# A change to a kernel

A Trainium2 kernel in Tile. Each change is traced through the code before it is run; then its result is given, and at the end why.

## The inputs

The reference program's inputs, by name, type and shape:

~~~text
L0_attn_x: float32 [2, 1024, 512]
L0_attn_Wqkv: float32 [512, 384]
L0_attn_bqkv: float32 [384]
L0_attn_Wo: float32 [128, 512]
L0_attn_bo: float32 [512]
L0_ffn_gate_qweight: int32 [64, 1376]
L0_ffn_gate_scales: float32 [4, 1376]
L0_ffn_gate_qzeros: int32 [4, 172]
L0_ffn_gate_g_idx: int32 [512]
L0_ffn_up_qweight: int32 [64, 1376]
L0_ffn_up_scales: float32 [4, 1376]
L0_ffn_up_qzeros: int32 [4, 172]
L0_ffn_up_g_idx: int32 [512]
L0_ffn_down_qweight: int32 [172, 512]
L0_ffn_down_scales: float32 [10, 512]
L0_ffn_down_qzeros: int32 [10, 64]
L0_ffn_down_g_idx: int32 [1376]
~~~

## The kernel

This version passes the check below. Parts that the changes do not touch are left out, as marked.

~~~python
import math
from contextlib import ExitStack
import concourse.bass as bass
import concourse.tile as tile
from concourse import mybir
from concourse.masks import make_identity
from concourse._compat import with_exitstack
F32 = mybir.dt.float32
F16 = mybir.dt.float16
BF16 = mybir.dt.bfloat16
I32 = mybir.dt.int32
AF = mybir.ActivationFunctionType
ALU = mybir.AluOpType
AX = mybir.AxisListType
PSUM = bass.MemoryType.PSUM
P = 128
PACK = 8
BITS = 4
MAXQ = 15
EPS = 1e-5
CB = 512
@with_exitstack
# ... lines 23 to 25 left out
):
    nc = tc.nc
    B, S, H = x.shape
    D = wo.shape[0]
    INTER = g_qw.shape[1]
    NTOK = B * S
    TB = 512
    NB = NTOK // TB
    TPB = TB // P
    KC = H // P
    FC = (INTER + P - 1) // P
    NCB = (INTER + CB - 1) // CB
    FPB = CB // P
    QT = S // P
    BPS = S // TB
    ISD = 1.0 / math.sqrt(D)
    def fw(fc):
        return min(P, INTER - fc * P)
    of = out.flatten_outer_dims()
    const = ctx.enter_context(tc.tile_pool(name="g_const", bufs=1))
    xnp = ctx.enter_context(tc.tile_pool(name="g_xnp", bufs=2))
    small = ctx.enter_context(tc.tile_pool(name="g_small", bufs=4))
    ps_mm = ctx.enter_context(tc.tile_pool(name="g_ps_mm", bufs=2, space=PSUM))
    ps_acc = ctx.enter_context(tc.tile_pool(name="g_ps_acc", bufs=2, space=PSUM))
    ps_tr = ctx.enter_context(tc.tile_pool(name="g_ps_tr", bufs=2, space=PSUM))
    wg = {}
    wu = {}
    for n in range(NCB):
        w = min(CB, INTER - n * CB)
        for kc in range(KC):
            wg[kc, n] = const.tile([P, w], F32, tag=f"wg{kc}_{n}", name=f"wg{kc}_{n}")
            wu[kc, n] = const.tile([P, w], F32, tag=f"wu{kc}_{n}", name=f"wu{kc}_{n}")
    wd = [const.tile([P, H], F32, tag=f"wd{fc}", name=f"wd{fc}") for fc in range(FC)]
    hG = [
        const.tile([P, min(4, FC - 4 * g), TB], F32, tag=f"hG{g}", name=f"hG{g}") for g in range((FC + 3) // 4)
    ]
    hT = [hG[fc // 4][:, fc % 4, :] for fc in range(FC)]
    wqkv_sb = const.tile([P, KC, 3 * D], F32, tag="wqkv", name="wqkv_sb")
    wo_sb = const.tile([P, H], F32, tag="wo", name="wo_sb")
    bo_sb = const.tile([P, H], F32, tag="bo", name="bo_sb")
    bqk_sb = const.tile([P, 2], F32, tag="bqk", name="bqk_sb")
    bv_sb = const.tile([P, D], F32, tag="bv", name="bv_sb")
    def norm_t(blk):
        mv = small.tile([P, TPB, 2], F32, tag="mv", name=f"mv_{blk}")
        for i in range(TPB):
            st = small.tile([P, 6], F32, tag="st", name=f"st_{blk}_{i}")
            nc.vector.bn_stats(st, xt[blk * TPB + i])
            nc.vector.bn_aggr(mv[:, i, :], st)
        ve = small.tile([P, TPB], F32, tag="ve", name=f"ve_{blk}")
        nc.vector.tensor_scalar(ve, mv[:, :, 1], EPS, None, ALU.add)
        sd = small.tile([P, TPB], F32, tag="sd", name=f"sd_{blk}")
        nc.scalar.activation(sd, ve, AF.Sqrt)
        r0 = small.tile([P, TPB], F32, tag="r0", name=f"r0_{blk}")
        nc.vector.reciprocal(r0, sd)
        t = small.tile([P, TPB], F32, tag="t", name=f"t_{blk}")
        nc.vector.tensor_mul(t, r0, r0)
        nc.vector.tensor_mul(t, t, ve)
        nc.vector.tensor_scalar(t, t, -0.5, 1.5, ALU.mult, ALU.add)
        r = small.tile([P, TPB], F32, tag="r", name=f"r_{blk}")
        nc.vector.tensor_mul(r, r0, t)
        xnT = xnp.tile([P, KC, TB], F32, tag="xnT", name=f"xnT_{blk}")
        for i in range(TPB):
            xn = xnp.tile([P, H], F32, tag="xn", name=f"xn_{blk}_{i}")
            nc.vector.tensor_scalar(
                xn, xt[blk * TPB + i], mv[:, i, 0:1], r[:, i : i + 1], ALU.subtract, ALU.mult
            )
            pt = ps_tr.tile([P, KC, P], F32, tag="tr", name=f"pt_{blk}_{i}")
            for kc in range(KC):
                nc.tensor.transpose(pt[:, kc, :], xn[:, kc * P : (kc + 1) * P], ident)
            nc.vector.tensor_copy(xnT[:, :, i * P : (i + 1) * P], pt)
        return xnT
    def gate_up(blk, xnT, dq=None):
        for fc in range(FC):
            w = fw(fc)
            n, c = fc // FPB, (fc % FPB) * P
            gu = ps_mm.tile([P, 2 * TB], F32, tag="mm", name=f"gu_{blk}_{fc}")
            for half, wt in ((0, wg), (1, wu)):
                for kc in range(KC):
# ... lines 104 to 109 left out
                    )
                if dq is not None:
                    dq(fc, half)
            sg = xnp.tile([P, TB], F32, tag="sg", name=f"sg_{blk}_{fc}")
            nc.scalar.activation(sg[:w], gu[:w, 0:TB], AF.Silu)
            nc.vector.tensor_mul(hT[fc][:w], sg[:w], gu[:w, TB : 2 * TB])
    def down(blk, store):
        for i in range(TPB):
            t = blk * TPB + i
            po = ps_acc.tile([P, H], F32, tag="acc", name=f"po_{blk}_{i}")
            for fc in range(FC):
# ... lines 121 to 127 left out
                )
            nc.vector.scalar_tensor_tensor(xt[t], po, 0.5, xt[t], ALU.mult, ALU.add)
            if store:
                nc.sync.dma_start(of[t * P : (t + 1) * P, :], xt[t])
    GW = {"g": (0, g_sc, g_qz, g_idx), "u": (32, u_sc, u_qz, u_idx), "d": (64, d_sc, d_qz, d_idx)}
    NG = {k: v[1].shape[0] for k, v in GW.items()}
    NP = 64 + NG["d"]
    with tc.tile_pool(name="g_dqc", bufs=1) as dqc, tc.tile_pool(name="g_dqp", bufs=2) as dqp:
        s_all = dqc.tile([NP, INTER], F32, tag="s_all", name="s_all")
        z_all = dqc.tile([NP, INTER], BF16, tag="z_all", name="z_all")
        oh = dqc.tile([NP, INTER], F32, tag="oh", name="oh")
        ohb = dqc.tile([NP, INTER], BF16, tag="ohb", name="ohb")
        sh = dqc.tile([P, 1], I32, tag="sh", name="sh")
        with tc.tile_pool(name="g_prep", bufs=1) as prep:
            qz = prep.tile([NP, INTER // PACK], I32, tag="qz", name="qz")
            idx = prep.tile([NP, INTER], I32, tag="idx", name="idx")
            neg = prep.tile([NP, INTER], F32, tag="neg", name="neg")
            gno = prep.tile([NP, 1], I32, tag="gno", name="gno")
            gnf = prep.tile([NP, 1], F32, tag="gnf", name="gnf")
            ng = prep.tile([NP, 1], F32, tag="ng", name="ng")
            ng1 = prep.tile([NP, 1], F32, tag="ng1", name="ng1")
            nc.vector.memset(idx, 0)
            nc.vector.memset(qz, 0)
            nc.gpsimd.memset(s_all, 0.0)
            nc.gpsimd.memset(gno, -1)
            nc.gpsimd.memset(ng, float(NG["g"]))
            nc.gpsimd.memset(ng[64:NP], float(NG["d"]))
            for p0, sc, zz, ix in GW.values():
                G, K = sc.shape[0], ix.shape[0]
                nc.sync.dma_start(idx[p0 : p0 + G, :K], ix.partition_broadcast(G))
                nc.sync.dma_start(qz[p0 : p0 + G, : zz.shape[1]], zz)
                nc.sync.dma_start(s_all[p0 : p0 + G, : sc.shape[1]], sc)
                nc.gpsimd.iota(gno[p0 : p0 + G], pattern=[[0, 1]], base=0, channel_multiplier=1)
            nc.vector.tensor_copy(gnf, gno)
            nc.vector.tensor_scalar(ng1, ng, -1.0, None, ALU.add)
            nc.gpsimd.iota(sh, pattern=[[0, 1]], base=0, channel_multiplier=1)
            nc.vector.tensor_scalar(sh, sh, PACK - 1, 2, ALU.bitwise_and, ALU.logical_shift_left)
            nc.vector.tensor_scalar(neg, idx, 0.0, ng, ALU.is_lt, ALU.mult)
            nc.vector.tensor_tensor(oh, idx, neg, ALU.add)
            nc.vector.tensor_scalar(oh, oh, 0.0, ng1, ALU.max, ALU.min)
            nc.vector.tensor_scalar(oh, oh, gnf, None, ALU.is_equal)
            nc.vector.tensor_copy(ohb, oh)
            zi = idx.rearrange("g (c j) -> g c j", j=PACK)
            for j in range(PACK):
                nc.vector.tensor_scalar(
                    zi[:, :, j], qz, BITS * j, MAXQ, ALU.logical_shift_right, ALU.bitwise_and
                )
            nc.vector.tensor_scalar(z_all, idx, 1.0, None, ALU.add)
        qws = {"g": g_qw, "u": u_qw, "d": d_qw}
        def dequant(which, kc, c0, dest):
# ... lines 178 to 183 left out
            raw = dqp.tile([P, CB], I32, tag="raw", name=f"raw_{nm}", bufs=2)
# ... lines 185 to 190 left out
            q = dqp.tile([P, CB], I32, tag="q", name=f"q_{nm}", bufs=1)
# ... lines 192 to 194 left out
            ps = ps_tr.tile([P, CB], F32, tag="tr", name=f"ps_{nm}")
            pz = ps_acc.tile([P, CB], F32, tag="acc", name=f"pz_{nm}")
# ... lines 197 to 203 left out
            qd = dqp.tile([P, CB], F32, tag="qd", name=f"qd_{nm}", bufs=1)
            nc.vector.tensor_tensor(qd[:rows, :w], q[:rows, :w], pz[:rows, :w], ALU.subtract)
            nc.vector.tensor_tensor(dest[:rows], qd[:rows, :w], ps[:rows, :w], ALU.mult)
        def col_block(n):
            return [
                lambda which=which, kc=kc, wt=wt: dequant(which, kc, n * CB, wt[kc, n])
                for which, wt in (("g", wg), ("u", wu))
                for kc in range(KC)
            ]
# ... lines 213 to 221 left out
        for fc in range(FC):
            slots.setdefault(2 * fc + 1, []).append(lambda fc=fc: dequant("d", fc, 0, wd[fc]))
        def dq_slot(fc, half):
            for work in slots.get(2 * fc + half, []):
                work()
        gate_up(0, xnT, dq_slot)
        nc.sync.dma_start(wqkv_sb, wqkv.rearrange("(kc p) f -> p kc f", p=P))
        nc.sync.dma_start(wo_sb, wo)
        nc.sync.dma_start(bo_sb, bo.partition_broadcast(P))
        nc.sync.dma_start(bv_sb, bqkv[2 * D : 3 * D].partition_broadcast(P))
        nc.sync.dma_start(bqk_sb, bqkv[0 : 2 * D].rearrange("(t p) -> p t", p=P))
    att_x = {}
    for blk in range(NB):
        if blk:
            gate_up(blk, xnT)
        if blk + 1 < NB:
            xnT = norm_t(blk + 1)
        else:
            for j in range(BPS):
                att_x[j] = norm_t(j)
        down(blk, False)
    with tc.tile_pool(name="g_att", bufs=1) as att, tc.tile_pool(name="g_attp", bufs=2) as attp:
        for b in range(B):
            b0 = b * BPS
            qT, kT, v = [], [], []
            for j in range(BPS):
                xa = att_x[b0 + j]
                for nm, col, dst in (("q", 0, qT), ("k", 1, kT)):
                    pq = ps_acc.tile([P, TB], F32, tag="acc", name=f"p{nm}_{b}_{j}")
# ... lines 251 to 258 left out
                    tt = att.tile([P, TB], F32, tag=f"{nm}{j}", name=f"{nm}T_{b}_{j}")
                    nc.vector.tensor_scalar(tt, pq, bqk_sb[:, col : col + 1], None, ALU.add)
                    dst.append(tt)
                pv = ps_acc.tile([P, TPB, D], F32, tag="acc", name=f"pv_{b}_{j}")
# ... lines 263 to 271 left out
                vt = att.tile([P, TPB, D], F32, tag=f"v{j}", name=f"v_{b}_{j}")
                for i in range(TPB):
                    nc.vector.tensor_tensor(vt[:, i, :], pv[:, i, :], bv_sb, ALU.add)
                v.append(vt)
            def scores(i):
                sc = ps_mm.tile([P, S], F32, tag="mm", name=f"sc_{b}_{i}")
                j, c = i // TPB, (i % TPB) * P
                for h in range(BPS):
                    nc.tensor.matmul(
                        sc[:, h * TB : (h + 1) * TB], qT[j][:, c : c + P], kT[h], start=True, stop=True
                    )
                mx = small.tile([P, 1], F32, tag="mx", name=f"mx_{b}_{i}")
                nc.vector.tensor_reduce(mx, sc, AX.X, ALU.max)
                nmx = small.tile([P, 1], F32, tag="nmx", name=f"nmx_{b}_{i}")
                nc.vector.tensor_scalar(nmx, mx, -ISD, None, ALU.mult)
                pr = attp.tile([P, S], F32, tag="pr", name=f"pr_{b}_{i}")
                sm = small.tile([P, 1], F32, tag="sm", name=f"sm_{b}_{i}")
                nc.scalar.activation(pr, sc, AF.Exp, bias=nmx, scale=ISD, accum_out=sm)
                rs = small.tile([P, 1], F32, tag="rs", name=f"rs_{b}_{i}", bufs=QT)
                nc.vector.reciprocal(rs, sm)
                xi = xt[b * QT + i]
                nc.gpsimd.tensor_tensor(xi, xi, bo_sb, ALU.add)
                return pr, rs
            def probs_t(i, pr):
                c = (i % TPB) * P
                for g in range(QT // 4):
                    pt = ps_tr.tile([P, 4, P], F32, tag="tr", name=f"ppt_{b}_{i}_{g}")
                    for kk in range(4):
                        kt = 4 * g + kk
                        nc.tensor.transpose(pt[:, kk, :], pr[:, kt * P : (kt + 1) * P], ident)
                    if g % 2:
                        nc.scalar.copy(hG[g][:, :, c : c + P], pt)
                    else:
                        nc.vector.tensor_copy(hG[g][:, :, c : c + P], pt)
            def attend(j, rss):
                po = ps_acc.tile([P, TB], F32, tag="acc", name=f"pav_{b}_{j}")
# ... lines 308 to 315 left out
                oT = attp.tile([P, TB], F32, tag="oT", name=f"oT_{b}_{j}")
                nc.vector.tensor_copy(oT, po)
                for i in range(TPB):
                    t = b * QT + j * TPB + i
                    pw = ps_acc.tile([P, H], F32, tag="acc", name=f"pw_{b}_{j}_{i}")
                    nc.tensor.matmul(pw, oT[:, i * P : (i + 1) * P], wo_sb, start=True, stop=True)
                    nc.vector.scalar_tensor_tensor(xt[t], pw, rss[i], xt[t], ALU.mult, ALU.add)
            state = {}
            for i in range(QT + 1):
                if i < QT:
                    state[i] = scores(i)
                if i == 2:
                    if b + 1 < B:
                        for j in range(BPS):
                            att_x[b0 + BPS + j] = norm_t(b0 + BPS + j)
                    else:
                        xnT = norm_t(0)
                if i > 0:
# ... lines 334 to 341 left out
SMIN, SMAX = 2.0**-14, 2.0**-6
XS = 2.0**10
HS = 2.0
QS = 2.0**4
WS = 2.0**10
OS = 2.0**-24
LNP = 14 * math.log(2.0)
class Fast:
    def __init__(self, tc, ins, out):
# ... lines 351 to 354 left out
        self.B, self.S, self.H = self.x.shape
# ... lines 356 to 358 left out
        self.KC = self.H // P
        self.FC = (self.INTER + P - 1) // P
        self.GD = self.d_sc.shape[0]
        self.NU = self.NTOK // 512
        self.blocks = [(0, 128), (128, 128), (256, 256), (512, 512), (1024, self.INTER - 1024)]
    def fw(self, fc):
        return min(P, self.INTER - fc * P)
    def load_x(self, p):
        xf = self.x.flatten_outer_dims()
        self.nc.sync.dma_start(
            self.xp[p], xf[2 * p * P : 2 * (p + 1) * P, :].rearrange("(t p) c -> p t c", p=P)
        )
    def before(self, const, ctx, dram):
        nc, tc = self.nc, self.tc
        KC, FC, H, INTER, GD = self.KC, self.FC, self.H, self.INTER, self.GD
        FCP = FC * P
        xf = self.x.flatten_outer_dims()
        pre = ctx.enter_context(tc.tile_pool(name="pre", bufs=1, side="right"))
        pps = ctx.enter_context(tc.tile_pool(name="pre_ps", bufs=1, space=PSUM))
        self.xp = [const.tile([P, 2, H], F32, tag=f"x{i}", name=f"x{i}") for i in range(self.NTOK // P // 2)]
        self.xt = [self.xp[i // 2][:, i % 2, :] for i in range(self.NTOK // P)]
        for i in range(4):
            eng = nc.sync if i % 2 == 0 else nc.scalar
            eng.dma_start(self.xt[i], xf[i * P : (i + 1) * P, :])
        NP = 64 + GD
        self.gw = {"g": (0, KC), "u": (32, KC), "d": (64, GD)}
        s_all = pre.tile([64, FCP], F32, name="s_all")
        qz = pre.tile([NP, INTER // PACK], I32, name="qz")
        nc.gpsimd.memset(qz, 0)
        nc.gpsimd.memset(s_all[:, INTER:FCP], 1.0)
        for k, z in (("g", self.g_qz), ("u", self.u_qz), ("d", self.d_qz)):
            p0, G = self.gw[k]
            nc.gpsimd.dma_start(qz[p0 : p0 + G, : z.shape[1]], z)
        raw0 = self.load_raw([("g", 0, 0), ("u", 0, 0)], self.blocks[0][1], pre, all_kc=True)
        for k, s in (("g", self.g_sc), ("u", self.u_sc)):
            p0, G = self.gw[k]
            nc.scalar.dma_start(s_all[p0 : p0 + G, :INTER], s)
        ga = pre.tile([P, 2, KC], I32, name="ga")
        gd = pre.tile([32, INTER // 32], I32, name="gd")
        nsc = INTER * KC // P
        nsd = GD * H // P
        sc = pre.tile([P, 3, nsc], F32, name="sc")
        nc.vector.memset(sc[:, 2, :], SMAX)
        flat = lambda s, p: s.rearrange("g c -> (g c)").rearrange("(p j) -> p j", p=p)
        nc.gpsimd.dma_start(ga[:, 0, :], self.g_idx.rearrange("(p j) -> p j", p=P))
        nc.gpsimd.dma_start(ga[:, 1, :], self.u_idx.rearrange("(p j) -> p j", p=P))
        nc.gpsimd.dma_start(gd, self.d_idx.rearrange("(p j) -> p j", p=32))
        nc.scalar.dma_start(sc[:, 0, :], flat(self.g_sc, P))
        nc.scalar.dma_start(sc[:, 1, :], flat(self.u_sc, P))
        nc.scalar.dma_start(sc[:, 2, 0:nsd], flat(self.d_sc, P))
        nr = (GD - 1) * H // P
        sa = pre.tile([P, nr], F32, name="sa")
        sb = pre.tile([P, nr], F32, name="sb")
        nc.scalar.dma_start(sa, flat(self.d_sc[0 : GD - 1, :], P))
        nc.scalar.dma_start(sb, flat(self.d_sc[1:GD, :], P))
        self.ident = const.tile([P, P], F32, tag="ident", name="ident")
        make_identity(nc, self.ident)
        self.sh = const.tile([P, 1], I32, tag="sh", name="sh")
        nc.gpsimd.iota(self.sh, pattern=[[0, 1]], base=0, channel_multiplier=1)
        nc.vector.tensor_scalar(self.sh, self.sh, PACK - 1, 2, ALU.bitwise_and, ALU.logical_shift_left)
        self.sel = const.tile([NP, GD, P], BF16, tag="sel", name="sel")
        for p0, G in self.gw.values():
            nc.scalar.copy(
                self.sel[p0 : p0 + G, 0:G, :],
                self.ident[p0 : p0 + G, p0 : p0 + G].unsqueeze(2).to_broadcast([G, G, P]),
            )
        self.z_all = const.tile([NP, INTER], BF16, tag="z_all", name="z_all")
        zi = pre.tile([NP, INTER // PACK, PACK], I32, name="zi")
        for j in range(PACK):
            nc.vector.tensor_scalar(zi[:, :, j], qz, BITS * j, MAXQ, ALU.logical_shift_right, ALU.bitwise_and)
        nc.vector.tensor_scalar(self.z_all, zi.rearrange("g c j -> g (c j)"), 1.0, None, ALU.add)
        self.small, self.f2, self.h2 = pre, pre, pre
        self.xT0 = const.tile([P, 2 * KC, 512], F16, tag="xT0", name="xT0")
        self.norm_t(0, "f0", self.xT0, first=True)
        ea = pre.tile([P, 2, KC], I32, name="ea")
        ed = pre.tile([32, INTER // 32], I32, name="ed")
        nc.gpsimd.iota(ea, pattern=[[0, 2], [1, KC]], base=0, channel_multiplier=KC)
        nc.gpsimd.iota(ed, pattern=[[1, INTER // 32]], base=0, channel_multiplier=INTER // 32)
        nc.vector.tensor_scalar(ea, ea, 7, None, ALU.logical_shift_right)
        nc.vector.tensor_scalar(ed, ed, 7, None, ALU.logical_shift_right)
        bad = pre.tile([P, 4], F32, name="bad")
        nea = pre.tile([P, 2, KC], F32, name="nea")
        ned = pre.tile([32, INTER // 32], F32, name="ned")
# ... lines 442 to 446 left out
        sq = pre.tile([P, 3 * nsc], F32, name="sq")
        scf = sc.rearrange("p a j -> p (a j)")
        nc.vector.tensor_tensor(sq, scf, scf, ALU.mult)
        lim = pre.tile([P, 2], F32, name="lim")
        nc.vector.tensor_reduce(lim[:, 0:1], sq, AX.X, ALU.min)
        nc.vector.tensor_reduce(lim[:, 1:2], sq, AX.X, ALU.max)
        nc.vector.tensor_scalar(bad[:, 2:3], lim[:, 0:1], SMIN * SMIN, None, ALU.is_lt)
        nc.vector.tensor_scalar(bad[:, 3:4], lim[:, 1:2], SMAX * SMAX, None, ALU.is_gt)
        b1 = pre.tile([P, 1], F32, name="b1")
        nc.vector.tensor_reduce(b1, bad, AX.X, ALU.max)
        ones = pre.tile([P, 1], F32, name="ones")
        nc.gpsimd.memset(ones, 1.0)
        pf = pps.tile([1, 1], F32, name="pf")
        nc.tensor.matmul(pf, b1, ones, start=True, stop=True)
        self.flag = const.tile([1, 1], I32, tag="flag", name="flag")
        nc.vector.tensor_copy(self.flag, pf)
        pst = [pps.tile([P, FC, KC], F32, name=f"pst{h}") for h in range(2)]
# ... lines 464 to 470 left out
        sT = pre.tile([P, 2, FC, KC], F32, name="sT")
        for h in range(2):
            nc.vector.tensor_copy(sT[:, h], pst[h])
        self.rho = const.tile([P, 2, FC, KC - 1], F32, tag="rho", name="rho")
        nc.vector.reciprocal(self.rho, sT[:, :, :, 1:KC])
        nc.vector.tensor_tensor(self.rho, self.rho, sT[:, :, :, 0 : KC - 1], ALU.mult)
        self.sF = const.tile([P, 2, FC], F32, tag="sF", name="sF")
        nc.vector.tensor_scalar(self.sF[:, 0, :], sT[:, 0, :, KC - 1], 1.0 / XS, None, ALU.mult)
        nc.vector.tensor_scalar(self.sF[:, 1, :], sT[:, 1, :, KC - 1], HS / XS, None, ALU.mult)
        w = self.blocks[0][1]
        self.iw = {}
        for kc in range(KC):
            self.iw[kc, 0] = const.tile([P, 2, w], F16, tag=f"iw{kc}_0", name=f"iw{kc}_0")
# ... lines 484 to 486 left out
        self.rd_d = dram.tile([P, nr], F32, name="rd_d")
        nc.scalar.dma_start(self.rd_d, sa)
    def norm_t(self, u, tag, xT, first=False):
        nc = self.nc
        mv = self.small.tile([P, 4, 2], F32, tag="mv", name=f"mv_{tag}")
        for i in range(4):
            st = self.small.tile([P, 6], F32, tag="st", name=f"st_{tag}_{i}", bufs=2)
            nc.vector.bn_stats(st, self.xt[4 * u + i])
            nc.vector.bn_aggr(mv[:, i, :], st)
        ve = self.small.tile([P, 4], F32, tag="ve", name=f"ve_{tag}")
        nc.vector.tensor_scalar(ve, mv[:, :, 1], EPS, None, ALU.add)
        y = self.small.tile([P, 4], F32, tag="y", name=f"y_{tag}")
        yi = self.small.tile([P, 4], I32, tag="yi", name=f"yi_{tag}")
        t = self.small.tile([P, 4], F32, tag="t", name=f"t_{tag}")
        nc.vector.tensor_scalar(yi, ve.bitcast(I32), 1, None, ALU.logical_shift_right)
        nc.vector.tensor_scalar(y.bitcast(I32), yi, -1.0, float(0x5F3759DF), ALU.mult, ALU.add)
        for n in range(3):
            nc.vector.tensor_tensor(t, y, y, ALU.mult)
            nc.vector.tensor_tensor(t, t, ve, ALU.mult)
            nc.vector.tensor_scalar(t, t, -0.5, 1.5, ALU.mult, ALU.add)
            nc.vector.scalar_tensor_tensor(y, y, XS if n == 2 else 1.0, t, ALU.mult, ALU.mult)
        for i in range(4):
            kw = dict(bufs=4) if first else {}
            xn = self.f2.tile([P, self.H], F32, tag="f2", name=f"xn_{tag}_{i}", **kw)
            nc.vector.tensor_scalar(
                xn, self.xt[4 * u + i], mv[:, i, 0:1], y[:, i : i + 1], ALU.subtract, ALU.mult
            )
            hl = self.h2.tile([P, 2, self.H], F16, tag="h2", name=f"hl_{tag}_{i}", **kw)
            nc.scalar.copy(hl[:, 0, :], xn)
            lo = nc.vector if first and i % 2 else nc.gpsimd
            lo.tensor_tensor(hl[:, 1, :], xn, hl[:, 0, :], ALU.subtract)
            nc.sync.dma_start(
                xT[:, :, i * P : (i + 1) * P], hl.rearrange("p a c -> p (a c)"), transpose=True
            )
    def load_raw(self, parts, w, pool, all_kc=False):
        nc = self.nc
        nm = "_".join(f"{k}{kc}_{c0}" for k, kc, c0 in parts)
        nk = self.KC if all_kc else 1
        if all_kc:
            raw = pool.tile([P, nk, 2, w], I32, tag="raw0", name=f"raw_{nm}")
        else:
            raw = pool.tile([P, 2, CB], I32, tag="raw", name=f"raw_{nm}", bufs=3)
        for j, (k, kc, c0) in enumerate(parts):
# ... lines 530 to 532 left out
            for n in range(nk):
# ... lines 534 to 537 left out
                )
                nc.sync.dma_start(raw[:, n, j] if all_kc else raw[:rows, j, :w], src)
        return raw
    def unpack(self, parts, w, raw, dest, pool, ps, **kw):
# ... lines 542 to 546 left out
        q = pool.tile([P, 2, CB if kw else w], I32, tag="q", name=f"q_{nm}", bufs=2)
        pz = [
            ps.tile([P, CB], F32, tag="gu", name=f"pz{j}_{nm}", bufs=4) for j in range(n)
# ... lines 550 to 565 left out
    def after(self, ctx):
        nc, tc = self.nc, self.tc
        KC, FC, H, INTER, GD, D = self.KC, self.FC, self.H, self.INTER, self.GD, self.D
        base = ctx.enter_context(tc.tile_pool(name="base", bufs=1))
        self.small = ctx.enter_context(tc.tile_pool(name="small", bufs=2))
        self.f2 = ctx.enter_context(tc.tile_pool(name="f2", bufs=5))
        self.h2 = ctx.enter_context(tc.tile_pool(name="h2", bufs=5))
        self.f4 = ctx.enter_context(tc.tile_pool(name="f4", bufs=2))
        self.xTp = ctx.enter_context(tc.tile_pool(name="xTp", bufs=2))
        self.qkp = ctx.enter_context(tc.tile_pool(name="qkp", bufs=3))
        self.ps = ctx.enter_context(tc.tile_pool(name="ps", bufs=2, space=PSUM))
        NU = self.NU
        self.rd = base.tile([P, GD - 1, H], F32, tag="rd", name="rd")
        self.sd9 = base.tile([P, H], F32, tag="sd9", name="sd9")
        for n, (c0, w) in enumerate(self.blocks):
            for kc in range(KC):
                if n:
                    self.iw[kc, n] = base.tile([P, 2, w], F16, tag=f"iw{kc}_{n}", name=f"iw{kc}_{n}")
        self.iwd2 = [
            base.tile([P, min(2, FC - f), H], F16, tag=f"iwd{f}", name=f"iwd{f}") for f in range(0, FC, 2)
        ]
        self.iwd = [self.iwd2[fc // 2][:, fc % 2, :] for fc in range(FC)]
        self.wq = base.tile([P, 2, KC, 3 * D], F16, tag="wq", name="wq")
        self.woh = base.tile([P, 2, H], F16, tag="woh", name="woh")
        self.bo_sb = base.tile([P, H], F32, tag="bo", name="bo_sb")
        self.bqk = base.tile([P, 2], F32, tag="bqk", name="bqk")
        self.bv = base.tile([P, D], F32, tag="bv", name="bv")
        self.scl = base.tile([P, 1], F32, tag="scl", name="scl")
        self.gam = base.tile([P, 1], F32, tag="gam", name="gam")
        xT = {("f", 0): self.xT0}
        def norm(k, u):
            t = self.xTp.tile([P, 2 * KC, 512], F16, tag="xT", name=f"xT_{k}{u}")
            self.norm_t(u, f"{k}{u}", t)
            xT[k, u] = t
        rd_row = self.rd_d.rearrange("p j -> (p j)")
        def load_rd(g):
            nc.sync.dma_start(self.rd[:, g, :], rd_row[g * H : (g + 1) * H].partition_broadcast(P))
        with tc.tile_pool(name="dq", bufs=1, side="right") as dq:
            def dq_parts(parts, w, dest):
                self.unpack(parts, w, self.load_raw(parts, w, dq), dest, dq, self.ps, cb=1)
            def dq_block(n):
                c0, w = self.blocks[n]
                for kc in range(KC):
                    dq_parts([("g", kc, c0), ("u", kc, c0)], w, self.iw[kc, n])
            def dq_down(f):
                dq_parts([("d", fc, 0) for fc in range(f, min(f + 2, FC))], H, self.iwd2[f // 2])
# ... lines 612 to 614 left out
            def hook0(fc):
                if fc % 2 == 0 and fc + 2 < FC:
                    dq_down(fc + 2)
                if fc < GD - 2:
                    load_rd(fc + 1)
                if fc in (0, 1, 4):
                    dq_block({0: 2, 1: 3, 4: 4}[fc])
                if fc == 2:
                    self.load_x(2)
                    self.load_x(3)
                    nc.sync.dma_start(self.sd9, self.d_sc[GD - 1, :].partition_broadcast(P))
                    nc.vector.tensor_scalar(self.sd9, self.sd9, 0.5 / HS, None, ALU.mult)
                if fc == 5:
                    norm("f", 1)
            self.ffn(0, xT["f", 0], "a", hook0)
        with tc.tile_pool(name="wp", bufs=1, side="right") as wp:
            def hook1(fc):
                if fc == 0:
                    self.load_x(4)
                    self.load_x(5)
                if fc == 2:
                    self.weights(wp)
                if fc == 5:
                    norm("f", 2)
            self.ffn(1, xT["f", 1], "a", hook1)
        with tc.tile_pool(name="att", bufs=2, side="right") as self.att:
            def hook2(fc):
                if fc == 0:
                    self.load_x(6)
                    self.load_x(7)
                if fc == 1:
                    norm("a", 0)
                if fc == 4:
                    self.qkv(0, xT["a", 0])
                    norm("f", 3)
            self.ffn(2, xT["f", 2], "a", hook2)
            def hook3(fc):
                if fc == 1:
                    norm("a", 1)
                if fc == 5:
                    self.qkv(1, xT["a", 1])
                if fc == 6:
                    norm("a", 2)
            self.ffn(3, xT["f", 3], "a", hook3)
            S, A = self.scores, self.attend
            S(0, 0)
            norm("a", 3)
            S(0, 1)
            self.qkv(2, xT["a", 2])
            A(0, 0)
            S(0, 2)
            A(0, 1)
            S(0, 3)
            self.qkv(3, xT["a", 3])
            norm("s", 0)
            A(0, 2)
            S(1, 0)
            A(0, 3)
            S(1, 1)
            norm("s", 1)
            A(1, 0)
            S(1, 2)
            A(1, 1)
            S(1, 3)
            A(1, 2)
            def hook4(fc):
                if fc == 0:
                    A(1, 3)
                if fc == 5:
                    norm("s", 2)
            self.ffn(0, xT["s", 0], "b", hook4)
        for u in range(1, NU):
            self.ffn(u, xT["s", u], "b", lambda fc: norm("s", u + 1) if fc == 5 and 2 <= u + 1 < NU and ("s", u + 1) not in xT else None)
    def ffn(self, u, xT, ph, hook):
        nc = self.nc
        KC, FC, H, GD = self.KC, self.FC, self.H, self.GD
        pd = []
        for p in range(2):
            pd.append(self.ps.tile([P, 2, H], F32, tag="d", name=f"pd_{ph}{u}_{p}"))
        for fc in range(FC):
            w = self.fw(fc)
            n = next(i for i, (c0, cw) in enumerate(self.blocks) if c0 <= fc * P < c0 + cw)
            c = fc * P - self.blocks[n][0]
            nm = f"{ph}{u}_{fc}"
            gu = [self.ps.tile([P, 512], F32, tag="gu", name=f"gu{h}_{nm}", bufs=4) for h in range(2)]
            for kc in range(KC):
                for h in range(2):
                    for part in range(2):
                        nc.tensor.matmul(
                            gu[h][:w],
                            self.iw[kc, n][:, h, c : c + w],
                            xT[:, part * KC + kc, :],
                            start=(kc == 0 and part == 0),
                            stop=(part == 1),
                            skip_group_check=True,
                        )
                    if kc < KC - 1:
                        r = self.rho[:w, h, fc, kc : kc + 1]
                        if h == 0 or kc == 0:
                            nc.scalar.mul(gu[h][:w], gu[h][:w], r)
                        else:
                            nc.vector.tensor_scalar(gu[h][:w], gu[h][:w], r, None, ALU.mult)
            sg = self.f2.tile([P, 512], F32, tag="f2", name=f"sg_{nm}")
            nc.scalar.activation(sg[:w], gu[0][:w], AF.Silu, scale=self.sF[:w, 0, fc : fc + 1])
# ... lines 719 to 721 left out
            hh = self.h2.tile([P, 2, 512], F16, tag="h2", name=f"hh_{nm}")
            nc.scalar.copy(hh[:w, 0, :], sg[:w])
            nc.gpsimd.tensor_tensor(hh[:w, 1, :], sg[:w], hh[:w, 0, :], ALU.subtract)
            for p in range(2):
                for t in range(2):
                    for part in range(2):
                        nc.tensor.matmul(
                            pd[p][:, t, :],
                            hh[:w, part, (2 * p + t) * P : (2 * p + t + 1) * P],
                            self.iwd[fc][:w],
                            start=(fc == 0 and part == 0),
                            stop=(part == 1),
                            skip_group_check=True,
                        )
                if fc < GD - 1:
                    nc.vector.tensor_tensor(
                        pd[p], pd[p], self.rd[:, fc, :].unsqueeze(1).to_broadcast([P, 2, H]), ALU.mult
                    )
            if hook is not None:
                hook(fc)
        of = self.out.flatten_outer_dims()
        for p in range(2):
            y = self.f4.tile([P, 2, H], F32, tag="f4", name=f"y_{ph}{u}_{p}")
            nc.vector.tensor_tensor(y, pd[p], self.sd9.unsqueeze(1).to_broadcast([P, 2, H]), ALU.mult)
            xp = self.xp[2 * u + p]
            nc.gpsimd.tensor_tensor(xp, xp, y, ALU.add)
            if ph == "b":
                r0 = (4 * u + 2 * p) * P
                nc.sync.dma_start(of[r0 : r0 + 2 * P, :].rearrange("(t p) c -> p t c", p=P), xp)
    def weights(self, wp):
        nc, tc = self.nc, self.tc
        KC, H, D = self.KC, self.H, self.D
        nc.sync.dma_start(self.bo_sb, self.bo.partition_broadcast(P))
        nc.sync.dma_start(self.bv, self.bqkv[2 * D : 3 * D].partition_broadcast(P))
        nc.sync.dma_start(self.bqk, self.bqkv[0 : 2 * D].rearrange("(t p) -> p t", p=P))
        w32 = wp.tile([P, KC, 3 * D], F32, name="w32")
        wo32 = wp.tile([P, H], F32, name="wo32")
        nc.sync.dma_start(w32, self.wqkv.rearrange("(kc p) f -> p kc f", p=P))
        nc.sync.dma_start(wo32, self.wo)
        b3 = wp.tile([P, 3], F32, name="b3")
        nc.sync.dma_start(b3, self.bqkv.rearrange("(t p) -> p t", p=P))
        wf = w32.rearrange("p k f -> p (k f)")
        mm = wp.tile([P, 6], F32, name="mm")
# ... lines 765 to 767 left out
        nc.vector.tensor_reduce(mm[:, 3:4], b3, AX.X, ALU.min)
        nc.vector.tensor_scalar(mm[:, 2:4], mm[:, 2:4], 1.0 / 512, None, ALU.mult)
        nc.vector.tensor_reduce(mm[:, 4:5], wo32, AX.X, ALU.max)
        nc.vector.tensor_reduce(mm[:, 5:6], wo32, AX.X, ALU.min)
        mn = wp.tile([P, 6], F32, name="mn")
        nc.vector.tensor_scalar(mn, mm, -1.0, None, ALU.mult)
        nc.vector.tensor_tensor(mm, mm, mn, ALU.max)
        m2 = wp.tile([P, 2], F32, name="m2")
        nc.vector.tensor_reduce(m2[:, 0:1], mm[:, 0:4], AX.X, ALU.max)
        nc.vector.tensor_reduce(m2[:, 1:2], mm[:, 4:6], AX.X, ALU.max)
        pm = self.ps.tile([P, 512], F32, tag="gu", name="pm", bufs=4)
        nc.tensor.transpose(pm[:2, 0:P], m2, self.ident)
        m1 = wp.tile([2, 1], F32, name="m1")
        nc.vector.tensor_reduce(m1, pm[:2, 0:P], AX.X, ALU.max)
        nc.vector.tensor_scalar(m1, m1, 2.0**-40, 2.0**40, ALU.max, ALU.min)
        pw = wp.tile([2, 2], F32, name="pw")
        nc.vector.tensor_scalar(
            pw[:, 0:1].bitcast(I32), m1.bitcast(I32), 0x7F800000, None, ALU.bitwise_and
        )
        nc.vector.tensor_scalar(
            pw[:, 1:2].bitcast(I32), pw[:, 0:1].bitcast(I32), -1.0, float(0x7F000000), ALU.mult, ALU.add
        )
        dg = wp.tile([2, 2, 2], F32, name="dg")
        for j in range(2):
            nc.vector.tensor_scalar(dg[:, j, :], self.ident[:2, :2], pw[:, j : j + 1], None, ALU.mult)
        on2 = wp.tile([2, P], F32, name="on2")
        nc.vector.memset(on2, 1.0)
        pn = self.ps.tile([P, 512], F32, tag="gu", name="pn", bufs=4)
        nc.tensor.matmul(pn[:, 0:4], on2, dg.rearrange("p a b -> p (a b)"), start=True, stop=True)
        ms = wp.tile([P, 4], F32, name="ms")
        nc.vector.tensor_copy(ms, pn[:, 0:4])
        inv = wp.tile([P, 2], F32, name="inv")
        nc.vector.tensor_scalar(inv, ms[:, 2:4], WS, None, ALU.mult)
        wqf = self.wq.rearrange("p a k f -> p a (k f)")
        nc.scalar.mul(wqf[:, 0, :], wf, inv[:, 0:1])
# ... lines 803 to 811 left out
        nc.vector.tensor_tensor(self.scl, ms[:, 0:1], ms[:, 0:1], ALU.mult)
        nc.vector.tensor_scalar(self.scl, self.scl, 1.0 / math.sqrt(D) / QS / QS, None, ALU.mult)
        nc.vector.tensor_tensor(self.gam, ms[:, 0:1], ms[:, 1:2], ALU.mult)
        nc.vector.tensor_scalar(self.gam, self.gam, 1.0 / (QS * OS * WS), None, ALU.mult)
    PARTS = ((0, 0), (0, 1), (1, 0))
    def qkv(self, u, xa):
        nc = self.nc
        KC, D = self.KC, self.D
        sq = QS / (XS * WS)
        qk = self.qkp.tile([P, 2, 2, 512], F16, tag="qk", name=f"qk_{u}")
        vv = self.qkp.tile([P, 2, 4, D], F16, tag="vv", name=f"vv_{u}", bufs=4)
        if u == 0:
            self.qk, self.vv = {}, {}
        self.qk[u], self.vv[u] = qk, vv
        for c in range(2):
            pq = self.ps.tile([P, 512], F32, tag="gu", name=f"pq_{u}_{c}", bufs=4)
            for kc in range(KC):
                for a, m in self.PARTS:
                    nc.tensor.matmul(
                        pq,
                        self.wq[:, a, kc, c * D : (c + 1) * D],
                        xa[:, m * KC + kc, :],
                        start=(kc == 0 and a == 0 and m == 0),
                        stop=(kc == KC - 1 and a == 1),
                    )
            t = self.f2.tile([P, 512], F32, tag="f2", name=f"tq_{u}_{c}")
            nc.vector.tensor_scalar(t, pq, sq, self.bqk[:, c : c + 1], ALU.mult, ALU.add)
            nc.scalar.copy(qk[:, c, 0, :], t)
            nc.gpsimd.tensor_tensor(qk[:, c, 1, :], t, qk[:, c, 0, :], ALU.subtract)
        pv = self.ps.tile([P, 4, D], F32, tag="gu", name=f"pv_{u}", bufs=4)
        for i in range(4):
            for kc in range(KC):
                for a, m in self.PARTS:
                    nc.tensor.matmul(
                        pv[:, i, :],
                        xa[:, a * KC + kc, i * P : (i + 1) * P],
                        self.wq[:, m, kc, 2 * D : 3 * D],
                        start=(kc == 0 and a == 0 and m == 0),
                        stop=(kc == KC - 1 and a == 1),
                    )
        t = self.f2.tile([P, 4, D], F32, tag="f2", name=f"tv_{u}")
        nc.vector.scalar_tensor_tensor(
            t, pv, sq, self.bv.unsqueeze(1).to_broadcast([P, 4, D]), ALU.mult, ALU.add
        )
        nc.scalar.copy(vv[:, 0], t)
        nc.gpsimd.tensor_tensor(vv[:, 1], t, vv[:, 0], ALU.subtract)
        for p in range(2):
            xp = self.xp[2 * u + p]
            nc.gpsimd.tensor_tensor(xp, xp, self.bo_sb.unsqueeze(1).to_broadcast([P, 2, self.H]), ALU.add)
    def scores(self, b, p):
        nc = self.nc
        S, QT = self.S, self.S // P
        pT = self.att.tile([P, 2 * QT, 2 * P], F16, tag="pT", name=f"pT_{b}_{p}", bufs=3)
        if b == 0 and p == 0:
            self.pT, self.rs = {}, {}
        self.pT[b, p] = pT
        for t in range(2):
            i = 2 * p + t
            qu = self.qk[2 * b + i // 4]
            sc = self.ps.tile([P, 2, 512], F32, tag="d", name=f"sc_{b}_{i}")
            for a, m in self.PARTS:
                for h in range(2):
                    nc.tensor.matmul(
                        sc[:, h, :],
                        qu[:, 0, a, (i % 4) * P : (i % 4 + 1) * P],
                        self.qk[2 * b + h][:, 1, m, :],
                        start=(a == 0 and m == 0),
                        stop=(a == 1),
                        skip_group_check=True,
                    )
            scf = sc.rearrange("p h t -> p (h t)")
            mx = self.small.tile([P, 1], F32, tag="mx", name=f"mx_{b}_{i}")
            nc.vector.tensor_reduce(mx, scf, AX.X, ALU.max)
            nmx = self.small.tile([P, 1], F32, tag="nmx", name=f"nmx_{b}_{i}")
            nc.vector.tensor_scalar(nmx, mx, self.scl, -1.0, ALU.mult, ALU.mult)
            nc.vector.tensor_scalar(nmx, nmx, LNP, None, ALU.add)
            pr = self.f4.tile([P, S], F32, tag="f4", name=f"pr_{b}_{i}")
            sm = self.small.tile([P, 1], F32, tag="sm", name=f"sm_{b}_{i}")
            nc.scalar.activation(pr, scf, AF.Exp, bias=nmx, scale=self.scl, accum_out=sm)
            rs = self.small.tile([P, 1], F32, tag="rs", name=f"rs_{b}_{i}", bufs=QT)
            nc.vector.reciprocal(rs, sm)
            nc.vector.tensor_scalar(rs, rs, self.gam, None, ALU.mult)
            self.rs[b, i] = rs
            ph = self.att.tile([P, 2, S], F16, tag="ph", name=f"ph_{b}_{i}", bufs=2)
            nc.scalar.copy(ph[:, 0, :], pr)
            nc.gpsimd.tensor_tensor(ph[:, 1, :], pr, ph[:, 0, :], ALU.subtract)
            nc.sync.dma_start(pT[:, :, t * P : (t + 1) * P], ph.rearrange("p a s -> p (a s)"), transpose=True)
    def attend(self, b, p):
        nc = self.nc
        QT = self.S // P
        pT = self.pT[b, p]
        po = self.ps.tile([P, 2 * P], F32, tag="gu", name=f"po_{b}_{p}", bufs=4)
        for kt in range(QT):
            for a, m in self.PARTS:
                nc.tensor.matmul(
                    po,
                    self.vv[2 * b + kt // 4][:, a, kt % 4, :],
                    pT[:, m * QT + kt, :],
                    start=(kt == 0 and a == 0 and m == 0),
                    stop=(kt == QT - 1 and a == 1),
                )
        oh = self.h2.tile([P, 2, 2 * P], F16, tag="h2", name=f"oh_{b}_{p}")
        nc.scalar.activation(oh[:, 0, :], po, AF.Copy, scale=OS)
        nc.vector.scalar_tensor_tensor(oh[:, 1, :], po, OS, oh[:, 0, :], ALU.mult, ALU.subtract)
        for t in range(2):
            i = 2 * p + t
            pw = self.ps.tile([P, self.H], F32, tag="gu", name=f"pw_{b}_{i}", bufs=4)
            for a, m in self.PARTS:
                nc.tensor.matmul(
                    pw,
                    oh[:, a, t * P : (t + 1) * P],
                    self.woh[:, m, :],
                    start=(a == 0 and m == 0),
                    stop=(a == 1),
                )
            xi = self.xt[b * QT + i]
            nc.vector.scalar_tensor_tensor(xi, pw, self.rs[b, i], xi, ALU.mult, ALU.add)
def macaron_block(tc, *args):
    nc = tc.nc
    ins, out = args[:-1], args[-1]
    with tc.tile_pool(name="const", bufs=1) as const, tc.tile_pool(
        name="dram", bufs=1, space=bass.MemoryType.DRAM
    ) as dram:
# ... lines 935 to 941 left out
        with cmp.Else():
            for p in range(2, len(fast.xp)):
                fast.load_x(p)
            general_block(tc, *args, fast.xt, fast.ident)
_INS = [
    "L0_attn_x", "L0_attn_Wqkv", "L0_attn_bqkv", "L0_attn_Wo", "L0_attn_bo",
# ... lines 948 to 951 left out
_OUTS = [((2, 1024, 512), "float32")]
def kernel(**inputs):
# ... lines 954 to 960 left out
    for name in _INS:
        a = _np.ascontiguousarray(inputs[name])
        arrays[f"in_{name}_dram"] = a
        args.append(nc.dram_tensor(f"in_{name}_dram", a.shape, _mybir.dt.from_np(a.dtype), kind="ExternalInput").ap())
    for i, (shape, dtype) in enumerate(_OUTS):
        dt = _mybir.dt.from_np(_np.dtype(dtype))
        args.append(nc.dram_tensor(f"out_{i}_dram", shape, dt, kind="ExternalOutput").ap())
# ... lines 968 to 973 left out
~~~

## The check

Each version is built for the chip and then run in the instruction-level simulator with its race detector on. The run must end, and the outputs must be finite and agree with the reference within bounds. A version can fail by a data race, a semaphore race, a deadlock, NaN or inf, wrong values, a read of memory that it has not written, or a refusal by the build. The simulator fills memory that was never written with NaN and refuses most reads of bytes that still belong to an earlier tile. Tile gives a tile its slot at its first write; tiles of one tag take their slots in the order in which the code first writes them, while other ready work may be reordered; a deadlock over slots is found when the kernel is built.

## Change 1, to the kernel above

~~~diff
--- before.py
+++ after.py
@@ -593,8 +593,8 @@
         self.scl = base.tile([P, 1], F32, tag="scl", name="scl")
         self.gam = base.tile([P, 1], F32, tag="gam", name="gam")
         xT = {("f", 0): self.xT0}
-        def norm(k, u):
-            t = self.xTp.tile([P, 2 * KC, 512], F16, tag="xT", name=f"xT_{k}{u}")
+        def norm(k, u, t=None):
+            t = t if t is not None else self.xTp.tile([P, 2 * KC, 512], F16, tag="xT", name=f"xT_{k}{u}")
             self.norm_t(u, f"{k}{u}", t)
             xT[k, u] = t
         rd_row = self.rd_d.rearrange("p j -> (p j)")
@@ -624,68 +624,52 @@
                     self.load_x(3)
                     nc.sync.dma_start(self.sd9, self.d_sc[GD - 1, :].partition_broadcast(P))
                     nc.vector.tensor_scalar(self.sd9, self.sd9, 0.5 / HS, None, ALU.mult)
-                if fc == 5:
-                    norm("f", 1)
             self.ffn(0, xT["f", 0], "a", hook0)
+            norm("f", 1)
         with tc.tile_pool(name="wp", bufs=1, side="right") as wp:
-            def hook1(fc):
-                if fc == 0:
-                    self.load_x(4)
-                    self.load_x(5)
-                if fc == 2:
-                    self.weights(wp)
-                if fc == 5:
-                    norm("f", 2)
-            self.ffn(1, xT["f", 1], "a", hook1)
+            self.ffn(1, xT["f", 1], "a")
+            norm("f", 2)
+            self.load_x(4)
+            self.load_x(5)
+            self.load_x(6)
+            self.load_x(7)
+            self.weights(wp)
         with tc.tile_pool(name="att", bufs=2, side="right") as self.att:
-            def hook2(fc):
-                if fc == 0:
-                    self.load_x(6)
-                    self.load_x(7)
-                if fc == 1:
-                    norm("a", 0)
-                if fc == 4:
-                    self.qkv(0, xT["a", 0])
-                    norm("f", 3)
-            self.ffn(2, xT["f", 2], "a", hook2)
-            def hook3(fc):
-                if fc == 1:
-                    norm("a", 1)
-                if fc == 5:
-                    self.qkv(1, xT["a", 1])
-                if fc == 6:
-                    norm("a", 2)
-            self.ffn(3, xT["f", 3], "a", hook3)
+            self.ffn(2, xT["f", 2], "a")
+            norm("f", 3)
+            self.ffn(3, xT["f", 3], "a")
+            norm("a", 0)
+            self.qkv(0, xT["a", 0])
+            norm("a", 1, self.xT0)
+            self.qkv(1, xT["a", 1])
+            norm("a", 2)
             S, A = self.scores, self.attend
             S(0, 0)
-            norm("a", 3)
             S(0, 1)
             self.qkv(2, xT["a", 2])
             A(0, 0)
+            norm("a", 3)
             S(0, 2)
             A(0, 1)
             S(0, 3)
             self.qkv(3, xT["a", 3])
-            norm("s", 0)
             A(0, 2)
             S(1, 0)
             A(0, 3)
+            norm("s", 0, self.xT0)
             S(1, 1)
-            norm("s", 1)
             A(1, 0)
             S(1, 2)
             A(1, 1)
+            norm("s", 1)
             S(1, 3)
             A(1, 2)
-            def hook4(fc):
-                if fc == 0:
-                    A(1, 3)
-                if fc == 5:
-                    norm("s", 2)
-            self.ffn(0, xT["s", 0], "b", hook4)
-        for u in range(1, NU):
-            self.ffn(u, xT["s", u], "b", lambda fc: norm("s", u + 1) if fc == 5 and 2 <= u + 1 < NU and ("s", u + 1) not in xT else None)
-    def ffn(self, u, xT, ph, hook):
+            A(1, 3)
+        for u in range(NU):
+            self.ffn(u, xT["s", u], "b")
+            if 2 <= u + 1 < NU:
+                norm("s", u + 1)
+    def ffn(self, u, xT, ph, hook=None):
         nc = self.nc
         KC, FC, H, GD = self.KC, self.FC, self.H, self.GD
         pd = []
@@ -744,7 +728,8 @@
             y = self.f4.tile([P, 2, H], F32, tag="f4", name=f"y_{ph}{u}_{p}")
             nc.vector.tensor_tensor(y, pd[p], self.sd9.unsqueeze(1).to_broadcast([P, 2, H]), ALU.mult)
             xp = self.xp[2 * u + p]
-            nc.gpsimd.tensor_tensor(xp, xp, y, ALU.add)
+            for t in range(2):
+                nc.gpsimd.tensor_tensor(xp[:, t, :], xp[:, t, :], y[:, t, :], ALU.add)
             if ph == "b":
                 r0 = (4 * u + 2 * p) * P
                 nc.sync.dma_start(of[r0 : r0 + 2 * P, :].rearrange("(t p) c -> p t c", p=P), xp)
@@ -855,9 +840,9 @@
         )
         nc.scalar.copy(vv[:, 0], t)
         nc.gpsimd.tensor_tensor(vv[:, 1], t, vv[:, 0], ALU.subtract)
-        for p in range(2):
-            xp = self.xp[2 * u + p]
-            nc.gpsimd.tensor_tensor(xp, xp, self.bo_sb.unsqueeze(1).to_broadcast([P, 2, self.H]), ALU.add)
+        for i in range(4):
+            xi = self.xt[4 * u + i]
+            nc.gpsimd.tensor_tensor(xi, xi, self.bo_sb, ALU.add)
     def scores(self, b, p):
         nc = self.nc
         S, QT = self.S, self.S // P
~~~

### Trace

1. The diff, hunk by hunk.
   - `norm` gains a third argument `t`. If given, it is used instead of a new `xTp` tile (tag `xT`, 2 slots).
   - hook0 loses `norm("f", 1)`, which now follows `self.ffn(0, ...)` inside the `dq` pool.
   - hook1 is removed. `norm("f", 2)`, then `load_x(4)` to `load_x(7)`, then `self.weights(wp)` follow ffn 1.
   - hook2 and hook3 are removed. Their norms and qkv calls come after ffn 2 and ffn 3, and a1 goes into `self.xT0`.
   - In the attention section a3, s0 and s1 move, s0 goes into `self.xT0`, and `A(1, 3)` is called before the `att` pool closes.
   - The "b" loop runs `u` from 0 to 3 with a plain norm after each ffn. `hook` defaults to None.
   - In `ffn`, the residual add on GpSimd becomes two adds of `[P, 512]`.
   - In `qkv`, the bias add becomes four adds over `xt`.

2. Shape of the borrowed buffer. `self.xT0 = const.tile([P, 2 * KC, 512], F16, ...)` matches the `xTp` tile exactly. It is 2*4*512*2 = 8192 bytes per partition in both places. The transposing DMA writes `xT[:, :, i * P : (i + 1) * P]` for i = 0..3, so all 512 columns are filled. No space is added.

3. Does `self.xT0` get overwritten too early? Its readers in order are ffn 0 "a" (f0), `self.qkv(1, ...)` (a1), and ffn 0 "b" (s0). The writes of a1 follow ffn 3, and those of s0 follow `self.qkv(1, xT["a", 1])`. Each earlier reader precedes the next writer in code, and Tile tracks write-after-read on the tile. `xT["f", 0]` is an alias that is never used again. This closes.

4. `xTp` slots, two of them. f1 takes 0 and f2 takes 1. f3 takes 0 after ffn 1 read f1. a0 takes 1 after ffn 2 read f2. a2 takes 0 after ffn 3 read f3. a3 takes 1 after `qkv(0)` read a0. s1 takes 0 after `qkv(2)` read a2. s2 takes 1 after `qkv(3)` read a3. s3 takes 0 after ffn 1 "b" read s1. Every release comes from an instruction written before the new first write, so no slot cycle forms here.

5. Which rows does each "f" norm read, and who wrote them? `norm_t(u)` starts with `nc.vector.bn_stats(st, self.xt[4 * u + i])`, and `self.xt` is defined by `self.xp[i // 2][:, i % 2, :]`.
   - u=0 reads xt 0..3, which are xp 0 and 1. `before` loads these with `eng.dma_start(self.xt[i], ...)` for i in range(4).
   - u=1 reads xt 4..7, which are xp 2 and 3. hook0 at fc == 2 runs `self.load_x(2)` and `self.load_x(3)`, and `norm("f", 1)` comes later. This is covered.
   - u=2 reads xt 8..11, which are xp 4 and 5. The new order is `self.ffn(1, xT["f", 1], "a")`, `norm("f", 2)`, `self.load_x(4)`, `self.load_x(5)`. The loads are written after the norm.
   - u=3 reads xt 12..15, which are xp 6 and 7. Those are loaded before ffn 2, so this is covered.

6. Does anything else fill xp 4 and 5 before `norm("f", 2)`? The printed writers of `self.xp` in class `Fast` are the `before` loop (xt 0..3), `load_x`, the adds in `ffn` and `qkv`, and the scalar_tensor_tensor in `attend`. ffn 0 touches xp 0 and 1, and ffn 1 touches `self.xp[2 * u + p]` = xp 2 and 3. The loop `for p in range(2, len(fast.xp)): fast.load_x(p)` and the call of `general_block` with `fast.xt` sit under `cmp.Else()`, the other branch. The left-out lines at 612 to 614 and 935 to 941 are not visible. The old code loaded 4 and 5 in hook1 at fc 0, ahead of its norm at fc 5, and that pair of lines was the visible source of the data.

7. Could scheduling rescue the order? Dependencies are taken from program order. The `bn_stats` reads come first and the later DMA is a writer behind them, so Tile makes the load wait for the reads. That removes any race and also fixes the wrong order. In the first trip, `bn_stats(st, self.xt[8])` reads 512 fp32 per partition that no instruction has written. The const tile `x4` has had no first write either, so it holds no loaded data at that point. The same holds for xt 9, 10 and 11.

8. What would follow if that read went through? The fill is NaN, so mean, variance and `xn` become NaN, f2 becomes NaN, and ffn 2 adds NaN into xp 4 and 5. The read itself comes before any of that.

9. `weights` after ffn 1: `wp` is still open, and `pm` and `pn` use tag `gu` with 4 buffers after ffn 1 has finished with its own. `self.bo_sb`, `self.wq` and the others are written before `qkv(0)`. This closes.

10. Attention order. `S(0, 0)` needs qk 0 and 1, both made before it. `qkp` has 3 slots for `qk`, so qk 3 reuses the slot of qk 0, whose last reader `S(0, 3)` is written before `qkv(3)`. For `pT` with 3 slots, at most two are pending at a time. s0 needs xt 0..3 final: `A(0, 0)` and `A(0, 1)` precede it. s1 needs xt 4..7: `A(0, 2)` and `A(0, 3)` precede it. s2 comes after `A(1, 0)` and `A(1, 1)`, and s3 after `A(1, 2)` and `A(1, 3)`. All close.

11. Split adds. `xp[:, t, :]`, `y[:, t, :]`, `xi` and `self.bo_sb` are `[P, 512]` fp32 in SBUF. The Trainium skill's PSUM page bars GpSimd from PSUM, and none of these lie there. The two halves of xp are disjoint, and each core keeps its own partitions, so the note on consecutive Pool instructions is not met. `ffn` guards with `if hook is not None`, so the default is safe.

12. Weighing. The buffer reuse, slots, attention order and split adds hold. The one fault is certain on every schedule: `norm("f", 2)` reads xp 4 and 5 before `load_x(4)` and `load_x(5)` write them. The forecast is a read of memory never written. NaN downstream is only its consequence, and a refusal by the build over a tile with no write is a lesser possibility.

Verdict before the run: it reads memory that it has not written, or goes out of bounds (chance of passing: 3 in 100).

### Result

The version read memory that it had not written, or went out of bounds.

~~~text
RuntimeError: Attempt to read data for sbuf tensor x4_70 (id: 10) accessed memory that's uninitialized
~~~

## Trying a fix

Steps 5 to 7 found this fault. The message's `x4_70` is `xp[4]`, holding xt 8 and 9, the first rows that `norm("f", 2)` reads before `load_x(4)`. `x5` has the same slip through `load_x(5)`. Both loads must be written ahead of that norm.

~~~diff
--- before.py
+++ after.py
@@ -629,7 +629,7 @@
         with tc.tile_pool(name="wp", bufs=1, side="right") as wp:
             self.ffn(1, xT["f", 1], "a")
-            norm("f", 2)
             self.load_x(4)
             self.load_x(5)
+            norm("f", 2)
             self.load_x(6)
             self.load_x(7)
~~~

The first writes of `x4` and `x5` now precede every read, so `bn_stats` waits for the loads. Pairs 6 and 7 are still loaded before `norm("f", 3)`. The patch adds no tile, so space and slot counts stay as they were. The remaining risk is a second fault that the early stop hid, in the moved norms, the reuse of `self.xT0` or the attention order, but recounting those finds each reader before the next writer. Chance of passing: 92 in 100.

The patched version passed the check.

The run confirms that loading pairs 4 and 5 before `norm("f", 2)` lets the check pass; the patched version was not run on a chip. The patch cures the fault: real rows of `x` reach the norm. It gives up no part of the change and keeps the straight-line order. The two loads could also stand before `self.ffn(1, xT["f", 1], "a")`, since ffn 1 touches only pairs 2 and 3. No hunk was tested alone.

## Why change 1 failed

The rule that decides is the check's own, in the message: bytes must be written before they are read. Before the change, hook1 kept it by loading pairs 4 and 5 at fc 0, ahead of its norm at fc 5.

On a chip (not run) the code would normalise leftover SBUF bytes into `xT["f", 2]` and give wrong rows, so the harm is not confined to the checker.

The trace in hindsight. Steps 5 to 7 decided it and hold: the row-by-row table of loads for each norm, then the finding that a later load is ordered behind the read. One detail of step 1 is false: the "b" loop does not norm after each ffn. `if 2 <= u + 1 < NU` calls it only after u = 1 and u = 2, for s2 and s3, as step 4 counts them. The forecast does not rest on that detail. The recount agrees: `xT0` holds 2 * 4 * 512 * 2 = 8192 bytes per partition, and at most two `pT` tiles are pending against three slots.

Step 6 left the omitted lines open; the message settles that none of them fills `x4` first. The doubt in step 12 about a build refusal is settled too, since the run reached the read. The patched version keeps the slot order, the reuse of `self.xT0`, the attention order and the split adds, which supports steps 3, 4, 10 and 11 in the simulator only.

To carry over. When hooks are flattened into straight-line calls, list for each call the rows it reads and check that the write that fills them, here a load, stands earlier in the code. Tile orders a later load behind the read and does not move it ahead.
